# First version of the whole fused kernel: table gathers, three cross layers through a products ring, and the top MLP, synchronised by hand

A Trainium2 kernel in raw Bass, reviewed for correctness before it was run.

## The reference

~~~python
import numpy as np
import jax
import jax.numpy as jnp
def _softmax(x, axis=-1):
    return jax.nn.softmax(x, axis=axis)
def _gelu(x):
    return jax.nn.gelu(x, approximate=True)
def _silu(x):
    return jax.nn.silu(x)
def _sigmoid(x):
    return jax.nn.sigmoid(x)
def _layernorm(x, axis=-1, eps=1e-05):
    m = jnp.mean(x, axis=axis, keepdims=True)
    v = jnp.var(x, axis=axis, keepdims=True)
    return (x - m) / jnp.sqrt(v + eps)
def _scatter_add(tgt, idx, src, axis=0):
    return tgt.at[idx].add(src)
def _segment_sum(src, seg, n):
    return jax.ops.segment_sum(src, seg, n)
kernel_name = 'mk_dlrm_tower_d1_rec_r8_a2801a'
def setup_inputs(seed: int=0):
    np.random.seed(seed)
    _w = jnp.asarray
    def _rec_inputs():
        import jax
        import jax.numpy as jnp
        _tk = jax.random.key(seed)
        dense_ctx = jax.random.normal(jax.random.fold_in(_tk, 190), (512, 16), jnp.float32)
        ids = jnp.stack([jax.random.randint(jax.random.fold_in(_tk, 200 + f), (512,), 0, v, jnp.int32) for f, v in enumerate([1250, 1000, 125000, 1250, 1250, 125000, 125000, 125000, 125000, 1250, 1250, 12500, 12500, 1000, 1000, 12500, 1250, 1250, 12500, 12500, 12500, 1250, 12500, 125000, 125000, 1250, 125000, 1250, 12500, 1000, 125000, 125000, 12500, 1000, 125000, 1000, 1250, 1250, 12500])], axis=1)
        tbl_0 = 0.05 * jax.random.normal(jax.random.fold_in(_tk, 500 + 0), (1250, 16), jnp.float32)
        tbl_1 = 0.05 * jax.random.normal(jax.random.fold_in(_tk, 500 + 1), (1000, 16), jnp.float32)
        tbl_2 = 0.05 * jax.random.normal(jax.random.fold_in(_tk, 500 + 2), (125000, 16), jnp.float32)
        tbl_3 = 0.05 * jax.random.normal(jax.random.fold_in(_tk, 500 + 3), (1250, 16), jnp.float32)
        tbl_4 = 0.05 * jax.random.normal(jax.random.fold_in(_tk, 500 + 4), (1250, 16), jnp.float32)
        tbl_5 = 0.05 * jax.random.normal(jax.random.fold_in(_tk, 500 + 5), (125000, 16), jnp.float32)
        tbl_6 = 0.05 * jax.random.normal(jax.random.fold_in(_tk, 500 + 6), (125000, 16), jnp.float32)
        tbl_7 = 0.05 * jax.random.normal(jax.random.fold_in(_tk, 500 + 7), (125000, 16), jnp.float32)
        tbl_8 = 0.05 * jax.random.normal(jax.random.fold_in(_tk, 500 + 8), (125000, 16), jnp.float32)
        tbl_9 = 0.05 * jax.random.normal(jax.random.fold_in(_tk, 500 + 9), (1250, 16), jnp.float32)
        tbl_10 = 0.05 * jax.random.normal(jax.random.fold_in(_tk, 500 + 10), (1250, 16), jnp.float32)
        tbl_11 = 0.05 * jax.random.normal(jax.random.fold_in(_tk, 500 + 11), (12500, 16), jnp.float32)
        tbl_12 = 0.05 * jax.random.normal(jax.random.fold_in(_tk, 500 + 12), (12500, 16), jnp.float32)
        tbl_13 = 0.05 * jax.random.normal(jax.random.fold_in(_tk, 500 + 13), (1000, 16), jnp.float32)
        tbl_14 = 0.05 * jax.random.normal(jax.random.fold_in(_tk, 500 + 14), (1000, 16), jnp.float32)
        tbl_15 = 0.05 * jax.random.normal(jax.random.fold_in(_tk, 500 + 15), (12500, 16), jnp.float32)
        tbl_16 = 0.05 * jax.random.normal(jax.random.fold_in(_tk, 500 + 16), (1250, 16), jnp.float32)
        tbl_17 = 0.05 * jax.random.normal(jax.random.fold_in(_tk, 500 + 17), (1250, 16), jnp.float32)
        tbl_18 = 0.05 * jax.random.normal(jax.random.fold_in(_tk, 500 + 18), (12500, 16), jnp.float32)
        tbl_19 = 0.05 * jax.random.normal(jax.random.fold_in(_tk, 500 + 19), (12500, 16), jnp.float32)
        tbl_20 = 0.05 * jax.random.normal(jax.random.fold_in(_tk, 500 + 20), (12500, 16), jnp.float32)
        tbl_21 = 0.05 * jax.random.normal(jax.random.fold_in(_tk, 500 + 21), (1250, 16), jnp.float32)
        tbl_22 = 0.05 * jax.random.normal(jax.random.fold_in(_tk, 500 + 22), (12500, 16), jnp.float32)
        tbl_23 = 0.05 * jax.random.normal(jax.random.fold_in(_tk, 500 + 23), (125000, 16), jnp.float32)
        tbl_24 = 0.05 * jax.random.normal(jax.random.fold_in(_tk, 500 + 24), (125000, 16), jnp.float32)
        tbl_25 = 0.05 * jax.random.normal(jax.random.fold_in(_tk, 500 + 25), (1250, 16), jnp.float32)
        tbl_26 = 0.05 * jax.random.normal(jax.random.fold_in(_tk, 500 + 26), (125000, 16), jnp.float32)
        tbl_27 = 0.05 * jax.random.normal(jax.random.fold_in(_tk, 500 + 27), (1250, 16), jnp.float32)
        tbl_28 = 0.05 * jax.random.normal(jax.random.fold_in(_tk, 500 + 28), (12500, 16), jnp.float32)
        tbl_29 = 0.05 * jax.random.normal(jax.random.fold_in(_tk, 500 + 29), (1000, 16), jnp.float32)
        tbl_30 = 0.05 * jax.random.normal(jax.random.fold_in(_tk, 500 + 30), (125000, 16), jnp.float32)
        tbl_31 = 0.05 * jax.random.normal(jax.random.fold_in(_tk, 500 + 31), (125000, 16), jnp.float32)
        tbl_32 = 0.05 * jax.random.normal(jax.random.fold_in(_tk, 500 + 32), (12500, 16), jnp.float32)
        tbl_33 = 0.05 * jax.random.normal(jax.random.fold_in(_tk, 500 + 33), (1000, 16), jnp.float32)
        tbl_34 = 0.05 * jax.random.normal(jax.random.fold_in(_tk, 500 + 34), (125000, 16), jnp.float32)
        tbl_35 = 0.05 * jax.random.normal(jax.random.fold_in(_tk, 500 + 35), (1000, 16), jnp.float32)
        tbl_36 = 0.05 * jax.random.normal(jax.random.fold_in(_tk, 500 + 36), (1250, 16), jnp.float32)
        tbl_37 = 0.05 * jax.random.normal(jax.random.fold_in(_tk, 500 + 37), (1250, 16), jnp.float32)
        tbl_38 = 0.05 * jax.random.normal(jax.random.fold_in(_tk, 500 + 38), (12500, 16), jnp.float32)
        _rk = jax.random.fold_in(_tk, 7)
        W_top1 = 0.0606339 * jax.random.normal(jax.random.fold_in(_tk, 801), (272, 512), jnp.float32)
        W_top2 = 0.0441942 * jax.random.normal(jax.random.fold_in(_tk, 802), (512, 256), jnp.float32)
        W_top3 = 0.0625 * jax.random.normal(jax.random.fold_in(_tk, 803), (256, 1), jnp.float32)
        b_top1 = jnp.zeros((512,), jnp.float32)
        b_top2 = jnp.zeros((256,), jnp.float32)
        return (dense_ctx, ids, tbl_0, tbl_1, tbl_2, tbl_3, tbl_4, tbl_5, tbl_6, tbl_7, tbl_8, tbl_9, tbl_10, tbl_11, tbl_12, tbl_13, tbl_14, tbl_15, tbl_16, tbl_17, tbl_18, tbl_19, tbl_20, tbl_21, tbl_22, tbl_23, tbl_24, tbl_25, tbl_26, tbl_27, tbl_28, tbl_29, tbl_30, tbl_31, tbl_32, tbl_33, tbl_34, tbl_35, tbl_36, tbl_37, tbl_38, W_top1, b_top1, W_top2, b_top2, W_top3)
    dense_ctx, ids, tbl_0, tbl_1, tbl_2, tbl_3, tbl_4, tbl_5, tbl_6, tbl_7, tbl_8, tbl_9, tbl_10, tbl_11, tbl_12, tbl_13, tbl_14, tbl_15, tbl_16, tbl_17, tbl_18, tbl_19, tbl_20, tbl_21, tbl_22, tbl_23, tbl_24, tbl_25, tbl_26, tbl_27, tbl_28, tbl_29, tbl_30, tbl_31, tbl_32, tbl_33, tbl_34, tbl_35, tbl_36, tbl_37, tbl_38, W_top1, b_top1, W_top2, b_top2, W_top3 = _rec_inputs()
    def _L0_rec_setup():
        import jax, jax.numpy as jnp
        import numpy as np
        B, F0, D = (256, 39, 16)
        LAYER_SIZES = [128, 128, 128]
        key = jax.random.key(seed)
        ks = jax.random.split(key, 1 + 2 * len(LAYER_SIZES))
        inputs = jax.random.normal(ks[0], (B, F0, D), dtype=jnp.float32)
        out = {'inputs': inputs}
        field_nums = [F0]
        for i, size in enumerate(LAYER_SIZES):
            fk = field_nums[-1]
            fan_in = F0 * fk
            scale = np.sqrt(2.0 / (fan_in + size)).astype(np.float32)
            out[f'w{i}'] = jax.random.normal(ks[1 + 2 * i], (F0, fk, size), dtype=jnp.float32) * scale
            out[f'b{i}'] = jnp.zeros((size,), dtype=jnp.float32)
            field_nums.append(size // 2)
        return out
    _L0_rec_all = _L0_rec_setup()
    _L0_rec_in = {k: v for k, v in _L0_rec_all.items() if k in ('w0', 'w1', 'w2', 'b0', 'b1', 'b2')}
    del _L0_rec_all
    return {'dense_ctx': dense_ctx, 'ids': ids, 'tbl_0': tbl_0, 'tbl_1': tbl_1, 'tbl_2': tbl_2, 'tbl_3': tbl_3, 'tbl_4': tbl_4, 'tbl_5': tbl_5, 'tbl_6': tbl_6, 'tbl_7': tbl_7, 'tbl_8': tbl_8, 'tbl_9': tbl_9, 'tbl_10': tbl_10, 'tbl_11': tbl_11, 'tbl_12': tbl_12, 'tbl_13': tbl_13, 'tbl_14': tbl_14, 'tbl_15': tbl_15, 'tbl_16': tbl_16, 'tbl_17': tbl_17, 'tbl_18': tbl_18, 'tbl_19': tbl_19, 'tbl_20': tbl_20, 'tbl_21': tbl_21, 'tbl_22': tbl_22, 'tbl_23': tbl_23, 'tbl_24': tbl_24, 'tbl_25': tbl_25, 'tbl_26': tbl_26, 'tbl_27': tbl_27, 'tbl_28': tbl_28, 'tbl_29': tbl_29, 'tbl_30': tbl_30, 'tbl_31': tbl_31, 'tbl_32': tbl_32, 'tbl_33': tbl_33, 'tbl_34': tbl_34, 'tbl_35': tbl_35, 'tbl_36': tbl_36, 'tbl_37': tbl_37, 'tbl_38': tbl_38, 'W_top1': W_top1, 'b_top1': b_top1, 'W_top2': W_top2, 'b_top2': b_top2, 'W_top3': W_top3, 'L0_rec_w0': _L0_rec_in['w0'], 'L0_rec_w1': _L0_rec_in['w1'], 'L0_rec_w2': _L0_rec_in['w2'], 'L0_rec_b0': _L0_rec_in['b0'], 'L0_rec_b1': _L0_rec_in['b1'], 'L0_rec_b2': _L0_rec_in['b2']}
def reference(dense_ctx, ids, tbl_0, tbl_1, tbl_2, tbl_3, tbl_4, tbl_5, tbl_6, tbl_7, tbl_8, tbl_9, tbl_10, tbl_11, tbl_12, tbl_13, tbl_14, tbl_15, tbl_16, tbl_17, tbl_18, tbl_19, tbl_20, tbl_21, tbl_22, tbl_23, tbl_24, tbl_25, tbl_26, tbl_27, tbl_28, tbl_29, tbl_30, tbl_31, tbl_32, tbl_33, tbl_34, tbl_35, tbl_36, tbl_37, tbl_38, W_top1, b_top1, W_top2, b_top2, W_top3, L0_rec_w0, L0_rec_w1, L0_rec_w2, L0_rec_b0, L0_rec_b1, L0_rec_b2):
    import jax
    import jax.numpy as jnp
    def _L0_rec_ref(inputs, w0, w1, w2, b0, b1, b2):
        import jax, jax.numpy as jnp
        import numpy as np
        B, F0, D = (256, 39, 16)
        LAYER_SIZES = [128, 128, 128]
        x0 = inputs
        xk = inputs
        params = [(w0, b0), (w1, b1), (w2, b2)]
        n_layers = len(params)
        direct = []
        for idx, (W, b) in enumerate(params):
            z = jnp.einsum('bhd,bkd,hks->bsd', x0, xk, W) + b[None, :, None]
            z = jax.nn.relu(z)
            if idx != n_layers - 1:
                half = z.shape[1] // 2
                xk = z[:, :half, :]
                direct.append(z[:, half:, :])
            else:
                direct.append(z)
        logit = jnp.sum(jnp.concatenate(direct, axis=1), axis=-1)
        return logit
    e = jnp.stack([tbl_0[ids[:, 0]], tbl_1[ids[:, 1]], tbl_2[ids[:, 2]], tbl_3[ids[:, 3]], tbl_4[ids[:, 4]], tbl_5[ids[:, 5]], tbl_6[ids[:, 6]], tbl_7[ids[:, 7]], tbl_8[ids[:, 8]], tbl_9[ids[:, 9]], tbl_10[ids[:, 10]], tbl_11[ids[:, 11]], tbl_12[ids[:, 12]], tbl_13[ids[:, 13]], tbl_14[ids[:, 14]], tbl_15[ids[:, 15]], tbl_16[ids[:, 16]], tbl_17[ids[:, 17]], tbl_18[ids[:, 18]], tbl_19[ids[:, 19]], tbl_20[ids[:, 20]], tbl_21[ids[:, 21]], tbl_22[ids[:, 22]], tbl_23[ids[:, 23]], tbl_24[ids[:, 24]], tbl_25[ids[:, 25]], tbl_26[ids[:, 26]], tbl_27[ids[:, 27]], tbl_28[ids[:, 28]], tbl_29[ids[:, 29]], tbl_30[ids[:, 30]], tbl_31[ids[:, 31]], tbl_32[ids[:, 32]], tbl_33[ids[:, 33]], tbl_34[ids[:, 34]], tbl_35[ids[:, 35]], tbl_36[ids[:, 36]], tbl_37[ids[:, 37]], tbl_38[ids[:, 38]]], axis=1)
    z = _L0_rec_ref(e, L0_rec_w0, L0_rec_w1, L0_rec_w2, L0_rec_b0, L0_rec_b1, L0_rec_b2)
    z = z.reshape(z.shape[0], -1)
    h = jnp.concatenate([z, dense_ctx], axis=1)
    h = jnp.maximum(h @ W_top1 + b_top1, 0.0)
    h = jnp.maximum(h @ W_top2 + b_top2, 0.0)
    y = h @ W_top3
    return y
_drawn_inputs = setup_inputs
def setup_inputs(seed=0):
    import zlib
    import numpy as np
    out = dict(_drawn_inputs(seed))
    spreads = {'b_top1': (0.0, 2.0),
     'b_top2': (0.0, 2.0),
     'L0_rec_b0': (0.0, 0.345),
     'L0_rec_b1': (0.0, 0.572),
     'L0_rec_b2': (0.0, 0.8)}
    factors = {'tbl_0': 8.0,
     'tbl_1': 8.0,
     'tbl_2': 8.0,
     'tbl_3': 8.0,
     'tbl_4': 8.0,
     'tbl_5': 8.0,
     'tbl_6': 8.0,
     'tbl_7': 8.0,
     'tbl_8': 8.0,
     'tbl_9': 8.0,
     'tbl_10': 8.0,
     'tbl_11': 8.0,
     'tbl_12': 8.0,
     'tbl_13': 8.0,
     'tbl_14': 8.0,
     'tbl_15': 8.0,
     'tbl_16': 8.0,
     'tbl_17': 8.0,
     'tbl_18': 8.0,
     'tbl_19': 8.0,
     'tbl_20': 8.0,
     'tbl_21': 8.0,
     'tbl_22': 8.0,
     'tbl_23': 8.0,
     'tbl_24': 8.0,
     'tbl_25': 8.0,
     'tbl_26': 8.0,
     'tbl_27': 8.0,
     'tbl_28': 8.0,
     'tbl_29': 8.0,
     'tbl_30': 8.0,
     'tbl_31': 8.0,
     'tbl_32': 8.0,
     'tbl_33': 8.0,
     'tbl_34': 8.0,
     'tbl_35': 8.0,
     'tbl_36': 8.0,
     'tbl_37': 8.0,
     'tbl_38': 8.0,
     'L0_rec_w0': 8.0,
     'L0_rec_w1': 6.474,
     'L0_rec_w2': 4.746,
     'dense_ctx': 8.0}
    for name, (base, spread) in spreads.items():
        noise = np.random.default_rng([zlib.crc32(name.encode()), seed]).standard_normal(out[name].shape)
        drawn = base * np.exp(spread * noise) if base else spread * noise
        out[name] = jnp.asarray(drawn.astype(out[name].dtype))
    for name, factor in factors.items():
        out[name] = (out[name] * factor).astype(out[name].dtype)
    return out
~~~

## The kernel

A first version; none has passed the check yet.

The kernel gathers 39 embedding rows per sample in 16 chunks of 32 samples and stages each chunk in a DRAM scratch, `x0_rows`, from which shifted and replicated copies are loaded. The vector engine forms pairwise products into a 16-slot ring and the tensor engine contracts them. Layer 0 uses the symmetry of its products to need only 20 shifts, with folded weights. The scalar engine applies bias and relu. Layer 0 of the next chunk runs between layers 1 and 2 of the current one, and the top MLP runs once at the end over all 512 samples.

~~~python
import numpy as np
import concourse.bass as bass
from concourse import mybir
from contextlib import ExitStack
B, F, D = 512, 39, 16
SIZES = [1250, 1000, 125000, 1250, 1250, 125000, 125000, 125000, 125000, 1250, 1250, 12500, 12500,
         1000, 1000, 12500, 1250, 1250, 12500, 12500, 12500, 1250, 12500, 125000, 125000, 1250,
         125000, 1250, 12500, 1000, 125000, 125000, 12500, 1000, 125000, 1000, 1250, 1250, 12500]
S, HALF = 128, 64
BC = 32
N = BC * D
C = B // BC
GR, GB = 3, 11
G0 = [0, GB, BC - GB]
GP = GR * F
SH = (F + 1) // 2
T0 = -(-SH // GR)
ROWS = F + SH - 1
T1 = -(-F // 2)
QT = T1 // 4
DENSE = 16
H1, H2 = 512, 256
RING = 16
def step(layer, tiles, partitions, position):
    groups, t = [], 0
    while t < tiles:
        n = 2 if t + 2 < tiles or (t + 2 == tiles and partitions[-1] == partitions[-2]) else 1
        groups.append((layer, t, n, partitions[t], position + t))
        t += n
    return groups
L1_GROUPS = step(1, T1, [S] * (T1 - 1) + [HALF], 0)
L0_GROUPS = step(0, T0, [GP] * (T0 - 1) + [(SH - GR * (T0 - 1)) * F], T1)
L2_AT = T1 + T0 + (T0 + T1) % 2
L2_GROUPS = step(2, T1, [S] * (T1 - 1) + [HALF], L2_AT)
BODY = L1_GROUPS + L0_GROUPS + L2_GROUPS
TURN = L2_AT + T1
assert TURN % RING == 0 and all(p % RING + n <= RING for _, _, n, _, p in BODY)
N1, N0 = len(L1_GROUPS), len(L0_GROUPS)
PER_BODY = len(BODY)
def groups_done(c, index):
    return N0 + PER_BODY * c + index + 1
def slot_free(c, group):
    _, _, n, _, position = group
    q, back = position + n - 1 - RING, 0
    if q < 0:
        q, back = q + TURN, 1
    index = max(i for i, g in enumerate(BODY) if g[4] <= q)
    if back and isinstance(c, int) and c == 0:
        return N0
    return groups_done(c - back, index)
def dlrm_cin_kernel(nc, ids, base, tables, dense, w0a, w0b, b0, bx0, w1, b1, bx1, w2, b2,
                    wt1, bt1, wt2, bt2, wt3, out):
    fp32, i32 = mybir.dt.float32, mybir.dt.int32
    ALU, ACT, AX = mybir.AluOpType, mybir.ActivationFunctionType, mybir.AxisListType
    RELU = ACT.Relu
    ctx = ExitStack()
    with ctx:
        def sb(name, shape, dt=fp32):
            return ctx.enter_context(nc.sbuf_tensor(name, shape, dt))
        def bank(name):
            return ctx.enter_context(nc.psum_tensor(name, [128, N], fp32))
        def sem(name):
            return ctx.enter_context(nc.semaphore(name))
        x0_rows = nc.dram_tensor("x0_rows", [C, ROWS, N], fp32, kind="Internal")
        ids_sb = sb("ids_sb", [GP, C * GB], i32)
        base_sb = sb("base_sb", [GP, 1], i32)
        rows_sb = sb("rows_sb", [GP, GB], i32)
        fence = sb("fence", [1, 1], i32)
        gathered = sb("gathered", [GP, GB * D])
        x0_same = sb("x0_same", [GP, N])
        x0_shifted = sb("x0_shifted", [GP, T0, N])
        x0_rep = sb("x0_rep", [128, 2 * T1, N])
        products = sb("products", [128, RING, N])
        w0_sb = sb("w0_sb", [GP, T0, S])
        w1_sb = sb("w1_sb", [128, T1, S])
        w2_sb = sb("w2_sb", [128, T1, S])
        b0_sb, bx0_sb = sb("b0_sb", [128, 1]), sb("bx0_sb", [128, 1])
        b1_sb, bx1_sb = sb("b1_sb", [128, 1]), sb("bx1_sb", [128, 1])
        b2_sb = sb("b2_sb", [128, 1])
        direct01 = sb("direct01", [128, N])
        direct2 = sb("direct2", [128, N])
        logit01 = sb("logit01", [128, B])
        logit2 = sb("logit2", [128, B])
        dense_sb = sb("dense_sb", [DENSE, B])
        wt1_sb = sb("wt1_sb", [128, 2, H1])
        wt1d_sb = sb("wt1d_sb", [DENSE, H1])
        wt2_sb = sb("wt2_sb", [128, H1 // 128, H2])
        wt3_sb = sb("wt3_sb", [128, H2 // 128])
        bt1_sb = sb("bt1_sb", [128, H1 // 128])
        bt2_sb = sb("bt2_sb", [128, H2 // 128])
        w0b_sb = products[0:GP, 0:2, :].rearrange("p a n -> p (a n)")[:, 0:T0 * S] \
            .rearrange("p (t s) -> p t s", s=S)
        w0a_sb = products[0:GP, 2:4, :].rearrange("p a n -> p (a n)")[:, 0:T0 * S] \
            .rearrange("p (t s) -> p t s", s=S)
        hidden1 = products[:, 0:4, :]
        hidden2 = products[:, 4:6, :]
        y_sb = products[0:1, 6, :]
        z = [bank("z0"), bank("z1"), bank("z2")]
        xk = [bank("xk0"), bank("xk1")]
        spare = [bank("spare0"), bank("spare1"), bank("spare2")]
        z_hidden1 = [spare[0], spare[1], spare[2], z[0]]
        z_hidden2 = [z[1], xk[0]]
        z_y = xk[1]
        ids_loaded = sem("ids_loaded")
        rows_made = sem("rows_made")
        gather_done = sem("gather_done")
        x0_written = sem("x0_written")
        w0_loaded = sem("w0_loaded")
        w0_added = sem("w0_added")
        w0_folded = sem("w0_folded")
        w1_loaded = sem("w1_loaded")
        w2_loaded = sem("w2_loaded")
        biases_loaded = sem("biases_loaded")
        top_loaded = sem("top_loaded")
        l0_loaded = sem("l0_loaded")
        rep_loaded = [sem(f"rep_loaded{q}") for q in range(4)]
        made = sem("made")
        used = sem("used")
        xk0_ready, xk1_ready = sem("xk0_ready"), sem("xk1_ready")
        direct0_ready, direct1_ready = sem("direct0_ready"), sem("direct1_ready")
        direct2_ready = sem("direct2_ready")
        logit01_ready, logit2_ready = sem("logit01_ready"), sem("logit2_ready")
        hidden1_done, hidden1_ready = sem("hidden1_done"), sem("hidden1_ready")
        hidden2_done, hidden2_ready = sem("hidden2_done"), sem("hidden2_ready")
        y_done, y_ready = sem("y_done"), sem("y_ready")
        stored = sem("stored")
        block = ctx.enter_context(nc.Block())
        WRITES = GR + 2
        L0_LOADS = 2 * GR
        @block.sync
        def _(sp):
            def load_layer0(c):
                for r in range(GR):
                    n = T0 if GR * (T0 - 1) + r < SH else T0 - 1
                    sp.dma_start(x0_same[r * F:(r + 1) * F, :],
                                 x0_rows[bass.ds(c, 1), 0:F, :].rearrange("a k n -> (a k) n")).then_inc(l0_loaded, 16)
                    src = x0_rows[bass.ds(c, 1), r:r + F, :].rearrange("a k n -> (a k) n").unsqueeze(1)
                    src = bass.AP(src.tensor, src.offset, [[N, F], [GR * N, n], [1, N]])
                    sp.dma_start(x0_shifted[r * F:(r + 1) * F, 0:n, :], src).then_inc(l0_loaded, 16)
            def load_replicated(c, half):
                for q in range(4):
                    for e in range(2):
                        n = QT if 2 * (QT * (q + 1) - 1) + e < F else QT - 1
                        src = x0_rows[bass.ds(c, 1), 2 * QT * q + e:2 * QT * q + e + 1, :]
                        src = bass.AP(src.tensor, src.offset, [[0, HALF], [2 * N, n], [1, N]])
                        sp.dma_start(x0_rep[e * HALF:(e + 1) * HALF, bass.ds(half * T1 + QT * q, n), :],
                                     src).then_inc(rep_loaded[q], 16)
            sp.dma_start(ids_sb[:, :], ids).then_inc(ids_loaded, 16)
            sp.dma_start(base_sb[:, :], base).then_inc(ids_loaded, 16)
            sp.dma_start(w0a_sb, w0a).then_inc(w0_loaded, 16)
            sp.dma_start(w0b_sb, w0b).then_inc(w0_loaded, 16)
            for c in range(2):
                sp.wait_ge(x0_written, 16 * WRITES * (c + 1))
                if c:
                    sp.wait_ge(made, N0)
                load_layer0(c)
                if c:
                    for q in range(4):
                        sp.wait_ge(rep_loaded[q], 32 * c)
                load_replicated(c, c)
            with sp.Fori(1, C // 2) as pair:
                for half in range(2):
                    c = pair * 2 + half
                    ahead_of_layer0 = sp.snap(groups_done(c - 2, N1 + N0 - 1))
                    sp.wait_ge(x0_written, 16 * WRITES * (c + 1))
                    for q in range(4):
                        sp.wait_ge(rep_loaded[q], 32 * c)
                    sp.wait_ge(made, ahead_of_layer0)
                    load_layer0(c)
                    sp.wait_ge(made, groups_done(c - 2, PER_BODY - 1))
                    load_replicated(c, half)
            sp.wait_ge(y_ready, 1)
            sp.dma_start(out.rearrange("b a -> a b"), y_sb).then_inc(stored, 16)
            sp.wait_ge(stored, 16)
        @block.gpsimd
        def _(pool):
            pool.wait_ge(ids_loaded, 32)
            with pool.Fori(0, C) as c:
                pool.wait_ge(gather_done, 16 * GB * c)
                pool.wait_ge(x0_written, 16 * WRITES * c)
                nc.gpsimd.tensor_tensor(rows_sb[:, :], ids_sb[:, bass.ds(c * GB, GB)],
                                        base_sb[:, 0:1].broadcast_to([GP, GB]), ALU.add).then_inc(rows_made, 1)
                pool.wait_ge(rows_made, c + 1)
                nc.gpsimd.tensor_tensor(fence[:, :], base_sb[0:1, :], base_sb[0:1, :], ALU.add)
                for j in range(GB):
                    pool.indirect_dma_start(out=gathered[:, j * D:(j + 1) * D], out_offset=None, in_=tables,
                                            in_offset=bass.IndirectOffsetOnAxis(ap=rows_sb[:, j:j + 1], axis=0)) \
                        .then_inc(gather_done, 16)
                pool.wait_ge(gather_done, 16 * GB * (c + 1))
                for g in range(GR):
                    skip = max(0, (G0[g - 1] + GB if g else 0) - G0[g])
                    cols = slice((G0[g] + skip) * D, (G0[g] + GB) * D)
                    pool.dma_start(x0_rows[bass.ds(c, 1), 0:F, cols].rearrange("a k n -> (a k) n"),
                                   gathered[g * F:(g + 1) * F, skip * D:GB * D]).then_inc(x0_written, 16)
                for g in range(GR):
                    skip = max(0, (G0[g - 1] + GB if g else 0) - G0[g])
                    cols = slice((G0[g] + skip) * D, (G0[g] + GB) * D)
                    pool.dma_start(x0_rows[bass.ds(c, 1), F:ROWS, cols].rearrange("a k n -> (a k) n"),
                                   gathered[g * F:g * F + ROWS - F, skip * D:GB * D]).then_inc(x0_written, 16)
        @block.vector
        def _(dve):
            def multiply(c, group):
                layer, t, n, p, position = group
                slot = position % RING
                if layer == 0:
                    rep, row = x0_shifted[0:p, t:t + n, :], x0_same[0:p, :]
                else:
                    at = c % 2 * T1 + t if isinstance(c, int) else (c % 2) * T1 + t
                    rep, row = x0_rep[0:p, bass.ds(at, n), :], xk[layer - 1][0:p, :]
                nc.vector.tensor_tensor(products[0:p, slot:slot + n, :], rep,
                                        row.unsqueeze(1).broadcast_to([p, n, N]), ALU.mult).then_inc(made, 1)
            def logits01(c):
                dve.wait_ge(direct1_ready, c + 1)
                nc.vector.tensor_reduce(logit01[:, bass.ds(c * BC, BC)],
                                        direct01[:, :].rearrange("s (b d) -> s b d", d=D),
                                        axis=AX.X, op=ALU.add).then_inc(logit01_ready, 1)
            def logits2(c):
                dve.wait_ge(direct2_ready, c + 1)
                nc.vector.tensor_reduce(logit2[:, bass.ds(c * BC, BC)],
                                        direct2[:, :].rearrange("s (b d) -> s b d", d=D),
                                        axis=AX.X, op=ALU.add).then_inc(logit2_ready, 1)
            def body(c, first=False, last=False):
                for index, group in enumerate(BODY):
                    layer, t = group[0], group[1]
                    if layer == 0 and last:
                        continue
                    if not (first and group[4] < N0):
                        dve.wait_ge(used, slot_free(c, group))
                    if layer == 1:
                        if t == 0:
                            dve.wait_ge(xk0_ready, c + 1)
                        for q in {t // QT, (t + group[2] - 1) // QT}:
                            dve.wait_ge(rep_loaded[q], 32 * (c + 1))
                    if layer == 0 and t == 0:
                        dve.wait_ge(l0_loaded, 16 * L0_LOADS * (c + 2))
                    if layer == 2 and t == 0:
                        dve.wait_ge(xk1_ready, c + 1)
                    multiply(c, group)
                    if index == 3 and not first:
                        logits2(c - 1)
                    if index == N1 + N0 + 2:
                        logits01(c)
            dve.wait_ge(w0_loaded, 32)
            nc.vector.tensor_tensor(w0_sb[:, :, :], w0a_sb, w0b_sb, ALU.add).then_inc(w0_added, 1)
            dve.wait_ge(w0_added, 1)
            nc.vector.tensor_copy(w0_sb[0:F, 0, :], w0a_sb[0:F, 0, :]).then_inc(w0_folded, 1)
            dve.wait_ge(w0_folded, 1)
            dve.wait_ge(l0_loaded, 16 * L0_LOADS)
            for group in L0_GROUPS:
                multiply(0, group)
            body(0, first=True)
            with dve.Fori(1, C - 1) as c:
                body(c)
            body(C - 1, last=True)
            logits2(C - 1)
        @block.tensor
        def _(pe):
            weight = [w0_sb, w1_sb, w2_sb]
            tiles = [T0, T1, T1]
            def contract(c, index, group):
                layer, t, n, p, position = group
                pe.wait_ge(made, groups_done(c, index))
                for i in range(n):
                    mm = nc.tensor.matmul(z[layer][:, :], weight[layer][0:p, t + i, :],
                                          products[0:p, position % RING + i, :],
                                          start=(t + i == 0), stop=(t + i == tiles[layer] - 1))
                mm.then_inc(used, 1)
            def body(c, first=False, last=False):
                for index, group in enumerate(BODY):
                    layer, t = group[0], group[1]
                    if layer == 0 and last:
                        continue
                    if t == 0 and layer == 0:
                        pe.wait_ge(direct0_ready, c + 1)
                    if t == 0 and layer == 1:
                        if first:
                            pe.wait_ge(w1_loaded, 32)
                        else:
                            pe.wait_ge(direct1_ready, c)
                    if t == 0 and layer == 2:
                        if first:
                            pe.wait_ge(w2_loaded, 32)
                        else:
                            pe.wait_ge(direct2_ready, c)
                    if last and layer == 2:
                        index -= N0
                    contract(c, index, group)
            pe.wait_ge(w0_folded, 1)
            for index, group in enumerate(L0_GROUPS):
                contract(0, index - N0, group)
            body(0, first=True)
            with pe.Fori(1, C - 1) as c:
                body(c)
            body(C - 1, last=True)
            pe.wait_ge(top_loaded, 16 * 7)
            pe.wait_ge(logit01_ready, C)
            for m in range(H1 // 128):
                cols = slice(m * 128, (m + 1) * 128)
                nc.tensor.matmul(z_hidden1[m][:, :], wt1d_sb[:, cols], dense_sb[:, :], start=True, stop=False)
                nc.tensor.matmul(z_hidden1[m][:, :], wt1_sb[:, 0, cols], logit01[:, :], start=False, stop=False)
            pe.wait_ge(logit2_ready, C)
            for m in range(H1 // 128):
                cols = slice(m * 128, (m + 1) * 128)
                nc.tensor.matmul(z_hidden1[m][:, :], wt1_sb[:, 1, cols], logit2[:, :],
                                 start=False, stop=True).then_inc(hidden1_done, 1)
            for k in range(H1 // 128):
                pe.wait_ge(hidden1_ready, k + 1)
                for m in range(H2 // 128):
                    mm = nc.tensor.matmul(z_hidden2[m][:, :], wt2_sb[:, k, m * 128:(m + 1) * 128], hidden1[:, k, :],
                                          start=(k == 0), stop=(k == H1 // 128 - 1))
                    if k == H1 // 128 - 1:
                        mm.then_inc(hidden2_done, 1)
            for k in range(H2 // 128):
                pe.wait_ge(hidden2_ready, k + 1)
                mm = nc.tensor.matmul(z_y[0:1, :], wt3_sb[:, k:k + 1], hidden2[:, k, :],
                                      start=(k == 0), stop=(k == H2 // 128 - 1))
            mm.then_inc(y_done, 1)
        @block.scalar
        def _(act):
            act.dma_start(b0_sb[:, :], b0).then_inc(biases_loaded, 16)
            act.dma_start(bx0_sb[:, :], bx0).then_inc(biases_loaded, 16)
            act.dma_start(b1_sb[:, :], b1).then_inc(biases_loaded, 16)
            act.dma_start(bx1_sb[:, :], bx1).then_inc(biases_loaded, 16)
            act.dma_start(b2_sb[:, :], b2).then_inc(biases_loaded, 16)
            for w_sb, w, loaded in ((w1_sb, w1, w1_loaded), (w2_sb, w2, w2_loaded)):
                full = (T1 - 1) * S
                rows = w.rearrange("h k s -> (h k) s")
                act.dma_start(w_sb[:, 0:T1 - 1, :], rows[0:full, :].rearrange("(t p) s -> p t s", p=S)) \
                    .then_inc(loaded, 16)
                act.dma_start(w_sb[0:HALF, T1 - 1, :], rows[full:full + HALF, :]).then_inc(loaded, 16)
            act.dma_start(dense_sb[:, :], dense).then_inc(top_loaded, 16)
            act.dma_start(wt1_sb[:, :, :], wt1[0:256, :].rearrange("(t p) m -> p t m", p=128)).then_inc(top_loaded, 16)
            act.dma_start(wt1d_sb[:, :], wt1[256:256 + DENSE, :]).then_inc(top_loaded, 16)
            act.dma_start(wt2_sb[:, :, :], wt2.rearrange("(t p) m -> p t m", p=128)).then_inc(top_loaded, 16)
            act.dma_start(wt3_sb[:, :], wt3).then_inc(top_loaded, 16)
            act.dma_start(bt1_sb[:, :], bt1).then_inc(top_loaded, 16)
            act.dma_start(bt2_sb[:, :], bt2).then_inc(top_loaded, 16)
            def relu(out, in_, bias):
                return nc.scalar.activation(out, in_, RELU, bias=bias)
            def after_layer0(c, done, wait_logits):
                act.wait_ge(used, done)
                relu(xk[0][HALF:S, :], z[0][HALF:S, :], bx0_sb[HALF:S, :])
                relu(xk[0][0:HALF, :], z[0][HALF:S, :], bx0_sb[HALF:S, :]).then_inc(xk0_ready, 1)
                if wait_logits:
                    act.wait_ge(logit01_ready, c)
                relu(direct01[0:HALF, :], z[0][0:HALF, :], b0_sb[0:HALF, :]).then_inc(direct0_ready, 1)
            def body(c, first=False, last=False):
                act.wait_ge(used, groups_done(c, N1 - 1))
                relu(xk[1][0:HALF, :], z[1][0:HALF, :], bx1_sb[0:HALF, :])
                relu(xk[1][HALF:S, :], z[1][0:HALF, :], bx1_sb[0:HALF, :]).then_inc(xk1_ready, 1)
                relu(direct01[HALF:S, :], z[1][HALF:S, :], b1_sb[HALF:S, :]).then_inc(direct1_ready, 1)
                if not last:
                    after_layer0(c + 1, groups_done(c, N1 + N0 - 1), True)
                act.wait_ge(used, groups_done(c, PER_BODY - 1) - (N0 if last else 0))
                if not first:
                    act.wait_ge(logit2_ready, c)
                relu(direct2[:, :], z[2][:, :], b2_sb[:, :]).then_inc(direct2_ready, 1)
            act.wait_ge(biases_loaded, 16 * 5)
            after_layer0(0, N0, False)
            body(0, first=True)
            with act.Fori(1, C - 1) as c:
                body(c)
            body(C - 1, last=True)
            act.wait_ge(top_loaded, 16 * 7)
            for m in range(H1 // 128):
                act.wait_ge(hidden1_done, m + 1)
                relu(hidden1[:, m, :], z_hidden1[m][:, :], bt1_sb[:, m:m + 1]).then_inc(hidden1_ready, 1)
            for m in range(H2 // 128):
                act.wait_ge(hidden2_done, m + 1)
                relu(hidden2[:, m, :], z_hidden2[m][:, :], bt2_sb[:, m:m + 1]).then_inc(hidden2_ready, 1)
            act.wait_ge(y_done, 1)
            nc.scalar.activation(y_sb, z_y[0:1, :], ACT.Copy).then_inc(y_ready, 1)
def kernel(**inputs):
    import numpy as _np
    import concourse.bacc as _bacc
    from concourse import mybir as _mybir
    from concourse.bass_utils import run_bass_kernel_spmd as _run
    a = {k: _np.asarray(v) for k, v in inputs.items()}
    batch = (_np.arange(C)[None, :, None] * BC + _np.asarray(G0)[:, None, None] + _np.arange(GB)[None, None, :])
    ids = a["ids"][batch]
    ids = ids.transpose(0, 3, 1, 2).reshape(GP, C * GB)
    starts = _np.concatenate([[0], _np.cumsum(SIZES)[:-1]]).astype(_np.int32)
    base = _np.tile(starts, GR).reshape(GP, 1)
    tables = _np.concatenate([a[f"tbl_{f}"] for f in range(F)], axis=0)
    shift = _np.arange(T0)[None, None, :] * GR + _np.arange(GR)[:, None, None]
    k = _np.broadcast_to(_np.arange(F)[None, :, None], (GR, F, T0))
    other = (k + shift) % F
    order = _np.concatenate([_np.arange(HALF, S), _np.arange(HALF)])
    w0 = a["L0_rec_w0"][:, :, order]
    b0, b1 = a["L0_rec_b0"][order], a["L0_rec_b1"]
    arrays = {
        "ids": ids, "base": base, "tables": tables, "dense": a["dense_ctx"].T,
        "w0a": w0[k, other].reshape(GP, T0, S), "w0b": w0[other, k].reshape(GP, T0, S),
        "b0": b0.reshape(S, 1), "bx0": _np.tile(b0[HALF:], 2).reshape(S, 1),
        "w1": a["L0_rec_w1"], "b1": b1.reshape(S, 1), "bx1": _np.tile(b1[:HALF], 2).reshape(S, 1),
        "w2": a["L0_rec_w2"], "b2": a["L0_rec_b2"].reshape(S, 1),
        "wt1": a["W_top1"], "bt1": a["b_top1"].reshape(H1 // 128, 128).T,
        "wt2": a["W_top2"], "bt2": a["b_top2"].reshape(H2 // 128, 128).T,
        "wt3": a["W_top3"].reshape(H2 // 128, 128).T,
    }
    nc = _bacc.Bacc("TRN2", target_bir_lowering=False, num_devices=1)
    sent, args = {}, []
    for name, v in arrays.items():
        v = _np.ascontiguousarray(v)
        sent[f"in_{name}"] = v
        args.append(nc.dram_tensor(f"in_{name}", v.shape, _mybir.dt.from_np(v.dtype), kind="ExternalInput").ap())
    args.append(nc.dram_tensor("out_y", (B, 1), _mybir.dt.float32, kind="ExternalOutput").ap())
    dlrm_cin_kernel(nc, *args)
    return _run(nc, [sent], core_ids=[0]).results[0]["out_y"]
~~~

## The check

The check is the build for the chip, then a run in the instruction-level simulator with its race detector on. The run must end, and the outputs must be finite and agree with the reference within bounds. The ways it can end:

A. it passes
B. a data race: two accesses to the same memory (SBUF, PSUM or DRAM) that nothing orders, a PSUM bank conflict among them
C. a semaphore race: a wait that different increments can meet, or an increment or clear that is not ordered with a wait and can change what the wait sees
D. deadlock or hang: instructions wait on each other for ever, whether the build finds the cycle, the simulator stops, or the run times out
E. NaN or inf turns up in an output or on the way
F. wrong values: finite, but they differ from the reference by more than the check allows
G. a read of memory that was never written or still holds another tile's data, or an access out of bounds
H. the build refuses the kernel: no space, an operand or instruction that the hardware rules do not allow, or a check of the builder such as low-precision accumulation
I. the chip stops the program with an error

## The review, before the run

**Scratch `x0_rows` and semaphore `x0_written` (least trust).** The gpsimd queue writes the scratch, and the sync queue reads it after `sp.wait_ge(x0_written, 16 * WRITES * (c + 1))`. `WRITES = GR + 2` is 5, so a chunk is taken as complete at 80.

The gpsimd loop issues two groups of stores. The first `for g in range(GR)` writes rows `0:F`, and the second `for g in range(GR)` writes rows `F:ROWS`. That is 3 + 3 = 6 DMAs of 16, or 96 per trip.

For chunk 0 the sync engine therefore waits for 80 while six unordered DMAs can raise the counter to 96. Any five of them, or a mixture of partial completions, meet the wait. The Trainium skill's page "DMA: Bandwidth & Descriptors" says that only the full count shows all data has landed, and that DMAs in flight on one semaphore can fill each other's count.

Two data hazards follow:
- `load_layer0(0)` reads rows up to 57 (r=1, k=38, t=6: 1+38+18). The `F:ROWS` columns of a late store may still be in flight.
- The next gpsimd trip passes `pool.wait_ge(x0_written, 16 * WRITES * c)` at 80. It may then gather into `gathered` while the sixth store still reads it.

The deficit grows by 16 per trip. At c=5 the sync engine's target is 480, which five full trips already supply, so the wait no longer covers chunk 5 at all. The ambiguity exists at the first wait, before any wrong read, so a semaphore race should be reported ahead of the data race.

**Other DMA counts.**
- `gather_done`: 11 gathers, waited at 176 per trip. Safe.
- `l0_loaded`: 2·3 = 6 DMAs, `L0_LOADS` = 6. The next batch is issued only after `made` proves that the vector engine passed the earlier wait. Safe.
- `rep_loaded[q]`: two DMAs, 32 per chunk. The sync engine waits for 32·c before issuing more. Safe.
- `biases_loaded` 5, `top_loaded` 7, `w1_loaded`/`w2_loaded` 2 each, `w0_loaded` 2. All match.

**Products ring.** There are 11 + 4 + 11 = 26 groups, `TURN` = 48 and slot = position mod 16.
- Position 0 reuses slots of positions 32–33 and waits for index 17 of the previous body. Position 28 waits for index 6 (positions 12–13). Both are right.
- In the last body layer 0 is skipped. Position 36 then waits for the first layer-2 group, which is already made, so the wait is only stricter. The tensor engine's `index -= N0` matches.
- The folding operands occupy slots 0–3. The prelude writes slots 4–10, and `w0_folded` closes the reads first.

**PSUM.**
- `z[0]`, `z[1]` and `z[2]` are guarded by `direct0_ready`, `direct1_ready` and `direct2_ready` before each layer's `start` after its first.
- `xk[0]` is rewritten only after `used` covers layer 1, and `xk[1]` only after layer 1 of the next body.
- The eight banks are exactly used. The top-MLP reuse of `z[0]`, `z[1]`, `xk[0]` and `xk[1]` is ordered through `logit01_ready`, `hidden1_ready` and `made`.
- Each vector instruction has at most one PSUM tensor input, as the PSUM page requires.

**`direct01`, `direct2`, logits.** `logit01_ready` and `logit2_ready` gate every rewrite. `logits01(c)` waits for `direct1_ready`, which follows both halves in scalar order. No wait cycle was found.

**Indices and layout.**
- `batch` is [GR, C, GB], so the transpose gives [GR, F, C, GB]. This agrees with `base`.
- Shifts 0–19 cover every unordered pair of 39 fields once, and shift 0 takes `w0a` alone.
- The last tiles read 78 and 64 partitions, so the unloaded parts are not read.
- `order` puts the direct half of layer 0 where `wt1` expects it.

**Space and numerics.** SBUF use is about 173 KiB per partition, below the roughly 208 KiB usable. All floating-point arithmetic is fp32, and the integer sums stay below 2^24.

**Build.** Register-valued waits, `(c % 2) * T1 + t`, and access patterns rebuilt from a dynamic `src.offset` leave a small risk.

Chances: A 1%, B 27%, C 61%, D 2%, E 0%, F 2%, G 2%, H 4%, I 1%.

Forecast: C.

## The result

The version failed with a semaphore race.

~~~text
SemaphoreRace: SP (I-57) waits for semaphore $103 x0_written >= 80, which can be met by Pool (I-310) (incremented it to 16), Pool (I-315) (incremented it to 32), Pool (I-320) (incremented it to 48), Pool (I-325) (incremented it to 64), Pool (I-330) (incremented it to 80) and also by Pool (I-315) (incremented it to 32), Pool (I-320) (incremented it to 48), Pool (I-325) (incremented it to 64), Pool (I-330) (incremented it to 80), Pool (I-335) (incremented it to 96): on hardware the wait may pass after either.
~~~

## The repair

A later version passed the same check. Against the failing version:

~~~diff
--- before.py
+++ after.py
@@ -125,7 +125,7 @@
         y_done, y_ready = sem("y_done"), sem("y_ready")
         stored = sem("stored")
         block = ctx.enter_context(nc.Block())
-        WRITES = GR + 2
+        WRITES = 2 * GR
         L0_LOADS = 2 * GR
         @block.sync
         def _(sp):
@@ -161,11 +161,10 @@
             with sp.Fori(1, C // 2) as pair:
                 for half in range(2):
                     c = pair * 2 + half
-                    ahead_of_layer0 = sp.snap(groups_done(c - 2, N1 + N0 - 1))
-                    sp.wait_ge(x0_written, 16 * WRITES * (c + 1))
                     for q in range(4):
                         sp.wait_ge(rep_loaded[q], 32 * c)
-                    sp.wait_ge(made, ahead_of_layer0)
+                    sp.wait_ge(x0_written, 16 * WRITES * (c + 1))
+                    sp.wait_ge(made, groups_done(c - 2, N1 + N0 - 1))
                     load_layer0(c)
                     sp.wait_ge(made, groups_done(c - 2, PER_BODY - 1))
                     load_replicated(c, half)
~~~

## Which parts matter

Each of these was run through the same check:

- only the part of the repair at lines 128 to 128 (from `WRITES = GR + 2`) of the failing version: passed the check
- only the part of the repair at lines 164 to 168 (from `ahead_of_layer0 = sp.snap(groups_done(c - 2, N1 + N0 - 1))`) of the failing version: failed with a semaphore race, as before

## Why

**The fault.** The count in `WRITES = GR + 2` does not match the number of stores that raise `x0_written`. `GR` is 3, so `WRITES` is 5. The gpsimd loop body holds two store loops, each headed `for g in range(GR):`. One writes rows `0:F` and the other writes rows `F:ROWS`. That is 3 + 3 = 6 DMAs, each with `.then_inc(x0_written, 16)`, so one trip adds 96. Every wait on the semaphore counts 80 per chunk.

**The arithmetic of the message.** The sync engine's wait is `sp.wait_ge(x0_written, 16 * WRITES * (c + 1))`. It asks for 80 only at c = 0, the first trip of `for c in range(2):`. The six Pool instructions in the message, I-310 to I-335 in steps of five, carry the counter from 16 to 96. They are therefore the six stores of the first gpsimd trip.

No wait stands between those six stores, so no wait orders their completions. The tool names two sets of five that both reach 80: one leaves out I-335, the other leaves out I-310. The wait may pass with either store still in flight, so it does not identify what has landed.

**What the same constant also weakens.** In the gpsimd loop, `pool.wait_ge(x0_written, 16 * WRITES * c)` protects `gathered` from being refilled while earlier stores still read it. At the second trip it asks for 80 of 96.

The shortfall is 16 per chunk and it accumulates. At c = 5 the sync engine asks for 80 · 6 = 480, and the five trips before it already supply 96 · 5 = 480. From there the wait requires nothing of the chunk about to be loaded. The check stopped on the first wait, so no run shows the effects of these later waits.

**What the repair does.** `WRITES = 2 * GR` makes the constant 6. The sync target becomes 96 · (c + 1), which is exactly what trips 0 to c add. The gpsimd wait becomes 96 · c, so no store of a trip is issued until all stores of earlier trips have landed.

The counter therefore cannot pass 96 · (c + 1) before all six stores of trip c are complete. Only one set of increments can meet each target. This cures the fault and does not merely quiet the checker: the read of `x0_rows` and the reuse of `gathered` now wait for every store.

The runs of the parts agree. The constant alone passed the check. The second hunk alone drops `ahead_of_layer0 = sp.snap(groups_done(c - 2, N1 + N0 - 1))`, moves the `rep_loaded` waits ahead of the `x0_written` wait and writes the `made` target inline. It failed with a semaphore race as before. That hunk leaves the count in `WRITES` and the wait named in the message unchanged.

**What stays open.** No run shows whether the failing version would have produced wrong values, or a reported data race, had the check gone on. The reason for the second hunk is not shown by any run.

## On a chip

Yes, harm is possible on a chip: the sync engine could load rows of `x0_rows` that a late store has not yet written, and a later gpsimd trip could overwrite `gathered` under a store still reading it, giving wrong values with no error. This rests on the code and on the Trainium skill's page "DMA: Bandwidth & Descriptors", which says that only the full count means all data has landed and that DMAs in flight on one semaphore can fill each other's count. It was not run on a chip.

## The review in hindsight

The review was right in cause and in letter. The deciding step was to count the `.then_inc(x0_written, 16)` calls in one gpsimd trip, "3 + 3 = 6 DMAs of 16, or 96 per trip", and to set that against the 80 that `WRITES = GR + 2` gives. It then placed the ambiguity at chunk 0, where the tool reported it.

It also separated the semaphore race from the two data hazards that follow from it, and argued that the ambiguous wait comes before any wrong read. That supported C over B, and the tool's report agrees.

Its counts for the other semaphores, the ring and the PSUM banks are consistent with the result: with the constant corrected and nothing else changed, the check passed. No real flaw stands out.

## What to carry to other kernels

For each semaphore with a hand-written count, count the increments issued in one trip from the loops that issue them, and compare the total with the constant used in every wait. A constant that is too small does not make its wait hang: the wait can pass early, and the shortfall grows with each trip of a cumulative count. When several DMAs in flight raise one semaphore, wait for the full total of the batch, since a smaller value does not say which transfers have landed. Hold back the next batch on that same total, or on a signal which proves that another engine passed the wait for it, as `made` does for `l0_loaded` here, so that its increments cannot fill the earlier count.
